# A change to a kernel

A Trainium2 kernel in Tile for eight cores. Each change is traced through the code before it is run; then its result is given, and at the end why.

## The inputs

From the reference program:

~~~python
kernel_name = 'mk_seq_preln_d1_jaxref_r8_961147'
_drawn_inputs = setup_float32
def setup_float32(seed: int=0):
    np.random.seed(seed)
    _w = jnp.asarray
    def _L0_attn_setup():
        import jax, jax.numpy as jnp
        import numpy as np
        import math
        B, S, DM = (1, 256, 512)
        H, HKV, HD = (32, 8, 128)
        EPS = 1e-06
        NEG_INF = -1e+30
        def _alibi_slopes(n_heads: int) -> np.ndarray:
            start = 2 ** (-2 ** (-(math.log2(n_heads) - 3)))
            return np.array([start * start ** i for i in range(n_heads)], dtype=np.float32)
        def _rmsnorm(t, w):
            tf = t.astype(jnp.float32)
            inv = jax.lax.rsqrt(jnp.mean(tf * tf, axis=-1, keepdims=True) + EPS)
            return (tf * inv * w).astype(t.dtype)
        key = jax.random.key(0)
        ks = jax.random.split(key, 5)
        std = 0.02
        return {'x': jax.random.normal(ks[0], (B, S, DM), dtype=jnp.float32), 'Wq': jax.random.normal(ks[1], (H * HD, DM), dtype=jnp.float32) * std, 'Wk': jax.random.normal(ks[2], (HKV * HD, DM), dtype=jnp.float32) * std, 'Wv': jax.random.normal(ks[3], (HKV * HD, DM), dtype=jnp.float32) * std, 'Wo': jax.random.normal(ks[4], (H * HD, DM), dtype=jnp.float32).T * (std / math.sqrt(2 * 32)), 'q_norm_w': jnp.ones((HD,), dtype=jnp.float32), 'k_norm_w': jnp.ones((HD,), dtype=jnp.float32)}
    _L0_attn_in = _L0_attn_setup()
    def _L0_ffn_setup():
        import jax, jax.numpy as jnp
        import numpy as np
        ALPHA = 32
        R = 16
        SCALING = ALPHA / R
        key = jax.random.key(0)
        k1, k2, k3, k4 = jax.random.split(key, 4)
        B_, S, D = (4, 256, 512)
        H, r, O = (8, R, 512)
        x = jax.random.normal(k1, (B_, S, D), dtype=jnp.float32)
        A = jax.random.normal(k2, (H, r, D), dtype=jnp.float32) * 0.02
        Bm = jax.random.normal(k3, (H, O, r), dtype=jnp.float32) * 0.02
        Wr = jax.random.normal(k4, (H, D), dtype=jnp.float32) * 0.02
        br = jnp.zeros((H,), dtype=jnp.float32)
        return {'x': x, 'A': A, 'B': Bm, 'Wr': Wr, 'br': br}
    _L0_ffn_in = _L0_ffn_setup()
    _d = {'L0_attn_x': _L0_attn_in['x'], 'L0_attn_Wq': _L0_attn_in['Wq'], 'L0_attn_Wk': _L0_attn_in['Wk'], 'L0_attn_Wv': _L0_attn_in['Wv'], 'L0_attn_Wo': _L0_attn_in['Wo'], 'L0_attn_q_norm_w': _L0_attn_in['q_norm_w'], 'L0_attn_k_norm_w': _L0_attn_in['k_norm_w'], 'L0_ffn_A': _L0_ffn_in['A'], 'L0_ffn_B': _L0_ffn_in['B'], 'L0_ffn_Wr': _L0_ffn_in['Wr'], 'L0_ffn_br': _L0_ffn_in['br']}
    _x0 = _d['L0_attn_x']
    _d['L0_attn_x'] = jax.random.normal(jax.random.fold_in(jax.random.key(0), 1), (2, 1024, 512), dtype=_x0.dtype)
    del _x0
    return _d
def setup_float32(seed=0):
    import zlib
    import numpy as np
    out = dict(_drawn_inputs(seed))
    spreads = {'L0_attn_q_norm_w': (1.0, 0.6), 'L0_attn_k_norm_w': (1.0, 0.6), 'L0_ffn_br': (0.0, 0.1)}
    factors = {'L0_attn_Wq': 3.269, 'L0_attn_Wk': 3.268}
    for name, (base, spread) in spreads.items():
        noise = np.random.default_rng([zlib.crc32(name.encode()), seed]).standard_normal(out[name].shape)
        drawn = base * np.exp(spread * noise) if base else spread * noise
        out[name] = jnp.asarray(drawn.astype(out[name].dtype))
    for name, factor in factors.items():
        out[name] = (out[name] * factor).astype(out[name].dtype)
    return out
def setup_inputs():
    return {k: jnp.asarray(v).astype(jnp.bfloat16) for k, v in setup_float32(0).items()}
~~~

## The kernel

This version passes the check below.

~~~python
import math
import numpy as np
from concourse import mybir
import concourse.bass as bass
from concourse.kernels.custom_comms.mesh import (
    tile_mesh_allgather_device,
    tile_mesh_reducescatter_device,
)
A = mybir.AluOpType
ET = mybir.EngineType
F = mybir.ActivationFunctionType
AX = mybir.AxisListType
BF = mybir.dt.bfloat16
F32 = mybir.dt.float32
GROUPS = [list(range(8))]
ALL = ("core_a", "core_b", "hbm")
B, S, D, HD, NH = 2, 1024, 512, 128, 4
CSHIFT = 8.0
NBINS = 44
PIECES = [(0, 0, 8), (1, 5, 3), (1, 2, 3), (1, 0, 2)]
FFN = [[0], [1], [3, 2]]
ROW = {0: 0, 1: 0, 3: 0, 2: 16 * PIECES[3][2]}
ROWS = [sum(16 * PIECES[k][2] for k in ks) for ks in FFN]
OF = {k: g for g, ks in enumerate(FFN) for k in ks}
UNITS = [(0, [h]) for h in range(NH)]
UNITS += [(1, [0, 1]), (1, [2, 3]), (2, [0, 1]), (2, [2, 3]), (3, [0, 1, 2, 3])]
TH = 13
def input_shard_spec():
    return {
        "L0_attn_Wq": (ALL, None),
        "L0_attn_Wk": (ALL, None),
        "L0_attn_Wv": (ALL, None),
        "L0_attn_Wo": (None, ALL),
    }
def _slopes():
    start = 2 ** (-2 ** (-(math.log2(32) - 3)))
    return np.array([start * start**i for i in range(32)], dtype=np.float32)
def merge(*streams):
    items = []
    for k, (st, lo, hi) in enumerate(streams):
        for i, f in enumerate(st):
            items.append((lo + (hi - lo) * (i + 0.5) / len(st), k, i, f))
    for _, _, _, f in sorted(items, key=lambda t: t[:3]):
        f()
def kernel(tc, ins, outs):
    nc = tc.nc
    x, out = ins["L0_attn_x"], outs[0]
    V, SC, PE, GP = nc.vector, nc.scalar, nc.tensor, nc.gpsimd
    negsl = np.ascontiguousarray(
        np.broadcast_to(-_slopes().reshape(8, 1, NH), (8, 128, NH)).astype(np.float32)
    )
    sl_dram = nc.inline_tensor(negsl, name="neg_slopes")
    id_dram = nc.inline_tensor(np.eye(128, dtype=np.float32), name="ident_f32")
    with (
        tc.sbuf_pool(name="const", bufs=1) as cp,
        tc.sbuf_pool(name="big", bufs=1) as big,
        tc.psum_pool(name="ps", bufs=1) as pp,
        tc.sbuf_pool(name="wk", bufs=2) as wk,
        tc.sbuf_pool(name="fin", bufs=2) as fin,
    ):
        xT = big.tile([128, 4, 2048], BF, name="xT")
        wT = big.tile([128, 4, 768], BF, name="wT")
        wTc = big.tile([128, 4, 768], BF, name="wTc")
        woT = big.tile([128, NH, D], BF, name="woT")
        qkT = [big.tile([128, 5, S], BF, name=f"qkT{b}") for b in range(B)]
        vext = [big.tile([128, 8, 130], BF, name=f"vext{b}") for b in range(B)]
        aT = [big.tile([128, NH, S], BF, name=f"aT{b}") for b in range(B)]
        dec = [big.tile([128, S], BF, name=f"dec{h}") for h in range(NH)]
        def one(shape, dt, name):
            return pp.tile(shape, dt, name=name, tag="one", bufs=4)
        turn = [0]
        def two(name):
            turn[0] ^= 1
            return pp.tile([128, S], F32, name=name, tag=f"sp{turn[0]}")
        SC.preload_act_table_set("natural_log_exp_and_others")
        xf = x[:, :, :].rearrange("b s d -> (b s) d")
        def load_x(t):
            nc.sync.dma_start_transpose(
                out=xT[:, :, t * 256 : (t + 1) * 256], in_=xf[t * 256 : (t + 1) * 256, :]
            )
        nc.sync.dma_start_transpose(out=wT[:, :, 0:512], in_=ins["L0_attn_Wq"][:, :])
        load_x(0)
        nc.sync.dma_start_transpose(out=wT[:, :, 512:640], in_=ins["L0_attn_Wk"][:, :])
        nc.sync.dma_start_transpose(out=wT[:, :, 640:768], in_=ins["L0_attn_Wv"][:, :])
        for t in range(1, 8):
            load_x(t)
        delta = cp.tile([128, S], F32, name="delta")
        GP.iota(delta[:], pattern=[[1, S]], base=0, channel_multiplier=-1, allow_small_or_imprecise_dtypes=True)
        GP.tensor_scalar_max(out=delta[:, 0:128], in0=delta[:, 0:128], scalar1=0.0)
        pid = nc.gpsimd.partition_id()
        pid_sp = nc.sync.partition_id()
        nsl = cp.tile([128, NH], F32, name="nsl")
        GP.dma_start(out=nsl[:], in_=sl_dram[bass.ds(pid, 1), :, :].rearrange("o p h -> (o p) h"))
        ident_f = cp.tile([128, 128], F32, name="ident_f")
        nsl_e = cp.tile([128, NH], F32, name="nsl_e")
        V.tensor_scalar(out=nsl_e[:], in0=nsl[:], scalar1=128e-6 / math.sqrt(128.0), scalar2=None, op0=A.mult)
        SC.dma_start(out=ident_f[:], in_=id_dram[:, :])
        wqk = cp.tile([128, 2, 128], BF, name="wqk")
        SC.dma_start(out=wqk[:, 0, :], in_=ins["L0_attn_q_norm_w"][:].unsqueeze(0).to_broadcast([128, 128]))
        SC.dma_start(out=wqk[:, 1, :], in_=ins["L0_attn_k_norm_w"][:].unsqueeze(0).to_broadcast([128, 128]))
        ident = cp.tile([128, 128], BF, name="ident")
        V.tensor_copy(ident[:], ident_f[:])
        meanm = cp.tile([128, 128], BF, name="meanm")
        V.memset(meanm[:], 1.0 / 512)
        ones = cp.tile([128, 1], BF, name="ones")
        V.memset(ones[:], 1.0 / 512)
        wq_w = cp.tile([128, 128], BF, name="wq_w")
        V.tensor_tensor(out=wq_w[:], in0=wqk[:, 0, :], in1=wqk[:, 1, :], op=A.mult)
        for b in range(B):
            GP.memset(vext[b][:, :, 128:130], 1.0)
        eps5 = cp.tile([128, 1], F32, name="eps5")
        V.memset(eps5[:], 1e-5)
        cbias = cp.tile([128, 1], F32, name="cbias")
        V.memset(cbias[:], CSHIFT)
        def decay(h):
            SC.activation(dec[h][:], delta[:], F.Exp, bias=cbias[:], scale=nsl[:, h : h + 1])
            GP.affine_select(
                out=dec[h][:, 0:128], in_=dec[h][:, 0:128], pattern=[[1, 128]],
                compare_op=A.is_ge, fill=0.0, base=0, channel_multiplier=-1,
            )
        awT = cp.tile([128, 4, 136], BF, name="awT")
        bT = cp.tile([128, D], BF, name="bT")
        xoT = [cp.tile([128, 4, M], BF, name=f"xoT{g}") for g, M in enumerate(ROWS)]
        vare = cp.tile([128, 16], F32, name="vare")
        rstd = cp.tile([128, 16], F32, name="rstd")
        EXS = math.sqrt(128.0) / 128e-6
        NT = 64 + NBINS + 1
        chk = cp.tile([128, NT], F32, name="chk")
        rls, acc = chk[:, 0:64], chk[:, 64 : 64 + NBINS]
        V.memset(chk[:], 1.0)
        lim = cp.tile([128, NT], F32, name="lim")
        V.memset(lim[:, 0:64], math.exp(10.0 - CSHIFT))
        V.memset(lim[:, 64 : 64 + NBINS], math.exp(62.0 + CSHIFT))
        V.memset(lim[:, 64 + NBINS : NT], math.exp(13.0))
        ones_f = cp.tile([128, 128], F32, name="ones_f")
        V.memset(ones_f[:], 1.0)
        bin_no = [0]
        def center(lo, hi):
            mp = one([128, 512], F32, "mean_ps")
            for c in range(4):
                PE.matmul(mp[:, 0 : hi - lo], lhsT=meanm[:], rhs=wT[:, c, lo:hi], start=c == 0, stop=c == 3)
            mb = wk.tile([128, 512], BF, name="mb")
            SC.activation(mb[:, 0 : hi - lo], mp[:, 0 : hi - lo], F.Copy)
            for c in range(4):
                V.tensor_tensor(out=wTc[:, c, lo:hi], in0=wT[:, c, lo:hi], in1=mb[:, 0 : hi - lo], op=A.subtract)
        def warm(n):
            wp = one([128, 128], F32, "warm_ps")
            for _ in range(n):
                PE.matmul(wp[:], lhsT=meanm[:], rhs=meanm[:], start=True, stop=True)
        xsq = {}
        def squares(eng, lo, hi, cs=range(4)):
            if lo not in xsq:
                xsq[lo] = wk.tile([128, 4, (hi - lo) * 128], BF, name="xsq", bufs=3)
            c0, c1 = cs[0], cs[-1] + 1
            xg = xT[:, c0:c1, lo * 128 : hi * 128]
            if eng is SC:
                SC.activation(xsq[lo][:, c0:c1, :], xg, F.Square)
            else:
                eng.tensor_tensor(out=xsq[lo][:, c0:c1, :], in0=xg, in1=xg, op=A.mult)
        def stats_mm(lo, hi, st):
            n = hi - lo
            for t in range(n):
                tok = slice((lo + t) * 128, (lo + t + 1) * 128)
                for c in range(4):
                    PE.matmul(st[:, t : t + 1], lhsT=xT[:, c, tok], rhs=ones[:], start=c == 0, stop=c == 3)
                for c in range(4):
                    PE.matmul(
                        st[:, n + t : n + t + 1], lhsT=xsq[lo][:, c, t * 128 : (t + 1) * 128], rhs=ones[:], start=c == 0, stop=c == 3
                    )
        def stats_post(lo, hi, st):
            n = hi - lo
            m2 = wk.tile([128, 4], F32, name="m2")
            SC.activation(m2[:, 0:n], st[:, 0:n], F.Square)
            V.scalar_tensor_tensor(out=vare[:, lo:hi], in0=st[:, n : 2 * n], scalar=1e-5, in1=m2[:, 0:n], op0=A.add, op1=A.subtract)
        def stats_fin(lo, hi):
            n = hi - lo
            lnv = wk.tile([128, 4], F32, name="lnv")
            SC.activation(lnv[:, 0:n], vare[:, lo:hi], F.Ln)
            SC.activation(rstd[:, lo:hi], lnv[:, 0:n], F.Exp, scale=-0.5)
        def qkv_ps(T):
            if T % 2 == 0 and T < TH:
                ps = two("qkv_ps")
                return ps[:, 0:512], ps[:, 512:768], ps[:, 0:640], ps[:, 768:800]
            return one([128, 512], F32, "pq")[:], one([128, 256], F32, "pk")[:], None, None
        def qkv_mm(T, ps, lo, hi):
            for c in range(4):
                PE.matmul(ps, lhsT=xT[:, c, T * 128 : (T + 1) * 128], rhs=wTc[:, c, lo:hi], start=c == 0, stop=c == 3)
        def qkv(T):
            ps = qkv_ps(T)
            qkv_mm(T, ps[0], 0, 512)
            qkv_mm(T, ps[1], 512, 768)
            return ps
        tiles = {}
        us, sqs = {}, {}
        def qkv_evac(T):
            pq, pk, pqk, _ = tiles[T]
            u = us[T] = wk.tile([128, 640], BF, name="u", bufs=5)
            if pqk is not None:
                SC.activation(u[:], pqk, F.Copy)
            else:
                SC.activation(u[:, 0:512], pq, F.Copy)
                SC.activation(u[:, 512:640], pk[:, 0:128], F.Copy)
        def qkv_square(T):
            sq = sqs[T] = wk.tile([128, 5, 128], BF, name="sq", bufs=3)
            uh = us[T][:].rearrange("p (h d) -> p h d", h=5)
            GP.tensor_tensor(out=sq[:, 0:2], in0=uh[:, 0:2], in1=uh[:, 0:2], op=A.mult)
            V.tensor_tensor(out=sq[:, 2:5], in0=uh[:, 2:5], in1=uh[:, 2:5], op=A.mult)
        def qkv_v(T):
            SC.activation(vext[T // 8][:, T % 8, 0:128], tiles[T][1][:, 128:256], F.Copy, scale=rstd[:, T : T + 1])
        shs, sss, rr = {}, {}, {}
        def qkv_half(T):
            sh = shs[T] = wk.tile([128, 5, 64], BF, name="sh", bufs=3)
            V.tensor_tensor(out=sh[:], in0=sqs[T][:, :, 0:64], in1=sqs[T][:, :, 64:128], op=A.add)
        def qkv_sum(T):
            ss = sss[T] = wk.tile([128, 5], F32, name="ss", bufs=3)
            V.tensor_reduce(out=ss[:], in_=shs[T][:], axis=AX.X, op=A.add)
        def qkv_ln(T):
            r = rr[T] = wk.tile([128, 5], F32, name="r", bufs=3)
            SC.activation(r[:], sss[T][:], F.Ln, bias=vare[:, T : T + 1], scale=1.0 / 128e-6)
        def qkv_r(T):
            SC.activation(rr[T][:], rr[T][:], F.Exp, scale=-0.5)
        def qkv_norm(T):
            b, bt = T // 8, T % 8
            u, r = us[T], rr[T]
            qkn = u
            uq, uk = u[:, 0:512].rearrange("p (h d) -> p h d", h=4), u[:, 512:640]
            GP.tensor_tensor(out=uk, in0=uk, in1=r[:, 4:5].to_broadcast([128, 128]), op=A.mult)
            V.tensor_tensor(out=uq, in0=uq, in1=r[:, 0:4].unsqueeze(2).to_broadcast([128, 4, 128]), op=A.mult)
            GP.tensor_tensor(out=uk, in0=uk, in1=wq_w[:], op=A.mult)
            nc.sync.dma_start_transpose(out=qkT[b][:, :, bt * 128 : (bt + 1) * 128], in_=qkn[:])
        xo = [cp.tile([M, D], BF, name=f"xo{g}") for g, M in enumerate(ROWS)]
        a_nat = cp.tile([128, D], BF, name="a_nat")
        wr_nat = cp.tile([8, D], BF, name="wr_nat")
        b_nat = cp.tile([128, 4, 8, 16], BF, name="b_nat")
        br_t = cp.tile([128, 8], BF, name="br_t")
        def load_b(c):
            nc.sync.dma_start(
                out=b_nat[:, c],
                in_=ins["L0_ffn_B"][:, c * 128 : (c + 1) * 128, :].rearrange("h o r -> o h r"),
            )
        def load_xo(k):
            b, f0, nf = PIECES[k]
            src = x[b, f0 * 128 : (f0 + nf) * 128, :].rearrange("(f s p) d -> s p f d", s=8, p=16)
            nc.sync.dma_start(
                out=xo[OF[k]][ROW[k] : ROW[k] + 16 * nf, :], in_=src[bass.ds(pid_sp, 1), :, :, :].rearrange("o p f d -> (o p) f d")
            )
        loads = [
            *[lambda c=c: load_b(c) for c in range(4)],
            *[lambda k=k: load_xo(k) for k in range(len(PIECES))],
            lambda: nc.sync.dma_start(out=br_t[:], in_=ins["L0_ffn_br"][:].unsqueeze(0).to_broadcast([128, 8])),
            lambda: nc.sync.dma_start_transpose(out=woT[:], in_=ins["L0_attn_Wo"][:, :]),
            lambda: nc.sync.dma_start(out=wr_nat[:], in_=ins["L0_ffn_Wr"][:, :]),
            lambda: nc.sync.dma_start(out=a_nat[:], in_=ins["L0_ffn_A"][:, :, :].rearrange("h r d -> (h r) d")),
        ]
        def ffn_center():
            am = wk.tile([128, 2], F32, name="am", bufs=1)
            V.tensor_reduce(out=am[:, 0:1], in_=a_nat[:], axis=AX.X, op=A.add)
            V.tensor_reduce(out=am[0:8, 1:2], in_=wr_nat[:], axis=AX.X, op=A.add)
            V.tensor_scalar(out=am[:, 0:1], in0=am[:, 0:1], scalar1=1.0 / 512, scalar2=None, op0=A.mult)
            V.tensor_scalar(out=am[0:8, 1:2], in0=am[0:8, 1:2], scalar1=1.0 / 512, scalar2=None, op0=A.mult)
            V.tensor_scalar(out=a_nat[:], in0=a_nat[:], scalar1=am[:, 0:1], scalar2=None, op0=A.subtract)
            V.tensor_scalar(out=wr_nat[:], in0=wr_nat[:], scalar1=am[0:8, 1:2], scalar2=None, op0=A.subtract)
        def prep_a():
            tp = one([128, 4, 136], BF, "tp")
            for c in range(4):
                PE.transpose(tp[:, c, 0:128], a_nat[:, c * 128 : (c + 1) * 128], ident[:])
                PE.transpose(tp[:, c, 128:136], wr_nat[:, c * 128 : (c + 1) * 128], ident[0:8, 0:8])
            V.tensor_copy(awT[:], tp[:])
        def prep_b():
            tp = one([128, 512], BF, "tp")
            for c in range(4):
                PE.transpose(tp[:, c * 128 : (c + 1) * 128], b_nat[:, c].rearrange("p h r -> p (h r)"), ident[:])
            V.tensor_copy(bT[:], tp[:])
        def prep_x(k):
            M = ROWS[k]
            tp = one([128, 4, M], BF, "tp")
            for c in range(4):
                PE.transpose(tp[:, c, :], xo[k][:, c * 128 : (c + 1) * 128], ident[0:M, 0:M])
            V.tensor_copy(xoT[k][:], tp[:])
        def bins_of(units):
            bins = []
            for u in sorted(units, key=lambda u: (-u[2], u[0], u[1])):
                for bn in bins:
                    if sum(v[2] for v in bn) + u[2] <= S:
                        bn.append(u)
                        break
                else:
                    bins.append([u])
            return bins
        def att_scores(k, hs, P):
            b, f0, nf = PIECES[k]
            ilo, ihi = f0 * 128, (f0 + nf) * 128
            units = [(h, jb, ihi - max(ilo, 128 * jb)) for h in hs for jb in range(f0 + nf)]
            def do(gi, bn):
                sp = two("sp")
                off = 0
                pos = []
                for h, jb, n in bn:
                    pos.append(off)
                    done = 0
                    while done < n:
                        w = min(n - done, 512 - (off + done) % 512)
                        PE.matmul(
                            sp[:, off + done : off + done + w],
                            lhsT=qkT[b][:, 4, jb * 128 : (jb + 1) * 128],
                            rhs=qkT[b][:, h, ihi - n + done : ihi - n + done + w],
                            start=True, stop=True,
                        )
                        done += w
                    off += n
                e = wk.tile([128, S], BF, name="e", bufs=3)
                nb = bin_no[0]
                bin_no[0] += 1
                SC.activation(e[:, 0:off], sp[:, 0:off], F.Exp, scale=EXS, accum_out=acc[:, nb : nb + 1])
                pt = wk.tile([128, S], BF, name=f"pt{gi}")
                for (h, jb, n), o in zip(bn, pos):
                    x0 = ihi - n - 128 * jb
                    (GP if k == 0 and gi == 3 and hs != [0] else V).tensor_tensor(out=pt[:, o : o + n], in0=e[:, o : o + n], in1=dec[h][:, x0 : x0 + n], op=A.mult)
                    P[h, jb] = (pt, o, ihi - n)
            return [lambda gi=gi, bn=bn: do(gi, bn) for gi, bn in enumerate(bins_of(units))]
        def att_values(k, hs, P):
            b, f0, nf = PIECES[k]
            res = []
            on = {}
            def grp(h, u0):
                if u0 == f0:
                    on[h] = wk.tile([128, 8 if b == 0 else 3, 128], BF, name=f"on{b}", bufs=2 if b == 0 else 4)
                ibs = list(range(u0, min(u0 + 3, f0 + nf)))
                pv = one([128, 3, 129], F32, "pv")
                for u, ib in enumerate(ibs):
                    for jb in range(ib + 1):
                        pt, o, i0 = P[h, jb]
                        c0 = o + ib * 128 - i0
                        PE.matmul(pv[:, u, :], lhsT=pt[:, c0 : c0 + 128], rhs=vext[b][:, jb, 0:129], start=jb == 0, stop=jb == ib)
                n = len(ibs)
                rl = rls[:, (b * 4 + h) * 8 + u0 : (b * 4 + h) * 8 + u0 + n]
                V.reciprocal(rl, pv[:, 0:n, 128])
                V.tensor_tensor(
                    out=on[h][:, u0 - f0 : u0 - f0 + n, :], in0=pv[:, 0:n, 0:128],
                    in1=rl.unsqueeze(2).to_broadcast([128, n, 128]), op=A.mult,
                )
            def tr(h):
                if b == 0 and h < 3:
                    nc.sync.dma_start_transpose(
                        out=aT[b][:, h, :].rearrange("p (t q) -> p t q", t=8), in_=on[h][:].rearrange("p t d -> p (t d)")
                    )
                    return
                tp = one([128, S], BF, "tpa")
                for f in range(nf):
                    PE.transpose(tp[:, f * 128 : (f + 1) * 128], on[h][:, f, :], ident[:])
                dst = aT[b][:, h, f0 * 128 : (f0 + nf) * 128]
                if b == 0:
                    V.tensor_copy(dst, tp[:, 0 : nf * 128])
                else:
                    SC.activation(dst, tp[:, 0 : nf * 128], F.Copy)
            for i, h in enumerate(hs):
                for u0 in range(f0, f0 + nf, 3):
                    res.append(lambda h=h, u0=u0: grp(h, u0))
            return res, [lambda h=h: tr(h) for h in hs]
        parts, reds = {}, {}
        part3 = cp.tile([128, PIECES[3][2], D + 2], BF, name="part3")
        V.memset(part3[:, :, D : D + 2], 0.0)
        def proj(k):
            b, f0, nf = PIECES[k]
            def do(f):
                if f == 0:
                    parts[k] = part3 if k == 3 else fin.tile([128, nf, D], BF, name=f"part{min(k, 1)}", bufs=1 + min(k, 1))
                wp = one([128, D], F32, "wp")
                for h in range(NH):
                    PE.matmul(wp[:], lhsT=aT[b][:, h, (f0 + f) * 128 : (f0 + f + 1) * 128], rhs=woT[:, h, :], start=h == 0, stop=h == 3)
                if f % 2 == 0:
                    SC.activation(parts[k][:, f, 0:D], wp[:], F.Copy)
                else:
                    V.tensor_copy(parts[k][:, f, 0:D], wp[:])
            def rs():
                g = OF[k]
                w = D + 2 if g == 2 else D
                if g not in reds:
                    reds[g] = fin.tile([ROWS[g], w], BF, name=f"red{g}", bufs=1)
                dst = reds[g][ROW[k] : ROW[k] + 16 * nf, 0 : D + 2 if k == 3 else D]
                tile_mesh_reducescatter_device(
                    tc, dst, parts[k][:], "R (S p) f n -> S (p f) n", replica_groups=GROUPS, op=A.add
                )
            return [lambda f=f: do(f) for f in range(nf)] + [rs]
        st = {}
        def ffn_a(g):
            M = ROWS[g]
            red = reds[g]
            tp = one([128, 4, M], BF, "tpf")
            for c in range(4):
                PE.transpose(tp[:, c, :], red[:, c * 128 : (c + 1) * 128], ident[0:M, 0:M])
            rT = fin.tile([128, 4, M], BF, name="rT")
            SC.activation(rT[:], tp[:], F.Copy)
            x1 = fin.tile([M, D], F32, name="x1")
            V.tensor_tensor(out=x1[:], in0=red[:, 0:D], in1=xo[g][:], op=A.add)
            bs = fin.tile([M, 6], F32, name="bs")
            V.bn_stats(out=bs[:], in_=x1[:])
            mv = fin.tile([M, 2], F32, name="mv")
            V.bn_aggr(out=mv[:], in_=bs[:])
            rs = fin.tile([M, 1], F32, name="rs")
            SC.activation(rs[:], mv[:, 1:2], F.Ln, bias=eps5[0:M, :])
            SC.activation(rs[:], rs[:], F.Exp, scale=-0.5)
            st[g] = (rT, rs, x1)
        def ffn_b(g):
            M = ROWS[g]
            rT, rs, x1 = st[g]
            lp = one([128, 8 + M], F32, "lp")
            for n_, t_ in enumerate((xoT[g], rT)):
                for c in range(4):
                    PE.matmul(lp[0:M, 0:8], lhsT=t_[:, c, :], rhs=awT[:, c, 128:136], start=n_ + c == 0, stop=n_ == 1 and c == 3)
            for n_, t_ in enumerate((xoT[g], rT)):
                for c in range(4):
                    PE.matmul(lp[:, 8 : 8 + M], lhsT=awT[:, c, 0:128], rhs=t_[:, c, :], start=n_ + c == 0, stop=n_ == 1 and c == 3)
            low = fin.tile([128, M], F32, name="low")
            SC.activation(low[:], lp[:, 8 : 8 + M], F.Copy)
            lg = fin.tile([M, 8], F32, name="lg")
            V.scalar_tensor_tensor(out=lg[:], in0=lp[0:M, 0:8], scalar=rs[:], in1=br_t[0:M, :], op0=A.mult, op1=A.add)
            nm = fin.tile([M, 1], F32, name="nm")
            V.tensor_reduce(out=nm[:], in_=lg[:], axis=AX.X, op=A.max, negate=True)
            es = fin.tile([M, 8, 16], BF, name="es")
            sm = fin.tile([M, 1], F32, name="sme")
            SC.activation(es[:], lg[:].unsqueeze(2).to_broadcast([M, 8, 16]), F.Exp, bias=nm[:], accum_out=sm[:])
            rc = fin.tile([M, 1], F32, name="rc")
            V.reciprocal(rc[:], sm[:])
            V.tensor_scalar(out=rc[:], in0=rc[:], scalar1=rs[:], scalar2=256.0, op0=A.mult, op1=A.mult)
            st[g] = (low, es, rc, x1)
        def ffn_c(g):
            M = ROWS[g]
            low, es, rc, x1 = st[g]
            et = one([128, M], BF, "et")
            PE.transpose(et[:], es[:].rearrange("p h r -> p (h r)"), ident[0:M, 0:M])
            loT = fin.tile([128, M], BF, name="loT")
            V.tensor_tensor(out=loT[:], in0=low[:], in1=et[:], op=A.mult)
            st[g] = (loT, rc, x1)
        def ffn_d(g):
            M = ROWS[g]
            loT, rc, x1 = st[g]
            fp = one([M, D], F32, "fp")
            PE.matmul(fp[:], lhsT=loT[:], rhs=bT[:], start=True, stop=True)
            y = fin.tile([M, D], BF, name="y")
            V.scalar_tensor_tensor(out=y[:], in0=fp[:], scalar=rc[:], in1=x1[:], op0=A.mult, op1=A.add)
            ev = fin.tile([M, 8, D], BF, name="ev")
            tile_mesh_allgather_device(tc, ev[:], y[:], "R P F -> S P R F", replica_groups=GROUPS)
            for k in FFN[g]:
                b, f0, nf = PIECES[k]
                dst = out[b, f0 * 128 : (f0 + nf) * 128, :].rearrange("(f s p) d -> p f s d", s=8, p=16)
                (SC if k == 3 else nc.sync).dma_start(out=dst, in_=ev[ROW[k] : ROW[k] + 16 * nf])
        okp = []
        def guard_most():
            ok = wk.tile([128, NT + 64], F32, name="ok", bufs=1)
            V.tensor_tensor(out=ok[:, 0:NT], in0=chk[:], in1=lim[:], op=A.is_le)
            V.tensor_scalar(out=ok[:, NT:], in0=rls, scalar1=math.exp(-75.0), scalar2=None, op0=A.is_ge)
            for o in (0, NT):
                V.memset(last_piece(ok[:, o : o + 64]), 0.0)
            okc = wk.tile([128, 1], F32, name="okc")
            V.tensor_reduce(out=okc[:], in_=ok[:], axis=AX.X, op=A.add)
            okp.append(okc)
        def last_piece(t):
            return t.rearrange("p (b h u) -> p b h u", b=2, h=4)[:, 1, :, 0 : PIECES[3][2]]
        def guard_last():
            n = 4 * PIECES[3][2]
            ok = wk.tile([128, 2, 4, n // 4], F32, name="okl", bufs=1)
            V.tensor_scalar(out=ok[:, 0], in0=last_piece(rls), scalar1=math.exp(10.0 - CSHIFT), scalar2=None, op0=A.is_le)
            V.tensor_scalar(out=ok[:, 1], in0=last_piece(rls), scalar1=math.exp(-75.0), scalar2=None, op0=A.is_ge)
            okc = wk.tile([128, 1], F32, name="okc")
            V.tensor_reduce(out=okc[:], in_=ok[:].rearrange("p a h u -> p (a h u)"), axis=AX.X, op=A.add)
            okp.append(okc)
            cnt = one([128, 1], F32, "okp")
            for i, t in enumerate(okp):
                PE.matmul(cnt[:], lhsT=ones_f[:], rhs=t[:], start=i == 0, stop=i == 1)
            V.tensor_scalar(
                out=part3[:, 0, D : D + 2], in0=cnt[:].to_broadcast([128, 2]),
                scalar1=128.0 * (NT + 64) - 0.5, scalar2=None, op0=A.is_lt,
            )
        def read_guard():
            fi = fin.tile([1, 1], mybir.dt.int32, name="fi", bufs=1)
            V.tensor_scalar(out=fi[:], in0=reds[2][0:1, D : D + 1], scalar1=1.0, scalar2=None, op0=A.min)
            return fi
        def slow_tile(b, T, hs=range(NH)):
            n = (T + 1) * 128
            GP.iota(delta[:, 0:n], pattern=[[-1, n]], base=T * 128, channel_multiplier=1, allow_small_or_imprecise_dtypes=True)
            for h in hs:
                sp = two("sp")
                for lo in range(0, n, 512):
                    hi = min(lo + 512, n)
                    PE.matmul(sp[:, lo:hi], lhsT=qkT[b][:, h, T * 128 : n], rhs=qkT[b][:, 4, lo:hi], start=True, stop=True)
                z = wk.tile([128, S], F32, name="z", tag="xsq", bufs=3)
                V.scalar_tensor_tensor(out=z[:, 0:n], in0=delta[:, 0:n], scalar=nsl_e[:, h : h + 1], in1=sp[:, 0:n], op0=A.mult, op1=A.add)
                GP.affine_select(
                    out=z[:, n - 128 : n], in_=z[:, n - 128 : n], pattern=[[-1, 128]],
                    compare_op=A.is_ge, fill=-1e30, base=0, channel_multiplier=1,
                )
                nm = wk.tile([128, 1], F32, name="nmx")
                V.tensor_reduce(out=nm[:], in_=z[:, 0:n], axis=AX.X, op=A.max, negate=True)
                V.tensor_scalar(out=nm[:], in0=nm[:], scalar1=EXS, scalar2=None, op0=A.mult)
                p = wk.tile([128, S], BF, name="p", tag="e", bufs=3)
                SC.activation(p[:, 0:n], z[:, 0:n], F.Exp, bias=nm[:], scale=EXS)
                tp = one([128, S], BF, "tps")
                for j in range(T + 1):
                    PE.transpose(tp[:, j * 128 : (j + 1) * 128], p[:, j * 128 : (j + 1) * 128], ident[:])
                pT = wk.tile([128, S], BF, name="pT", tag="pt0", bufs=2)
                V.tensor_copy(pT[:, 0:n], tp[:, 0:n])
                pv = one([128, 129], F32, "pvs")
                for j in range(T + 1):
                    PE.matmul(pv[:], lhsT=pT[:, j * 128 : (j + 1) * 128], rhs=vext[b][:, j, 0:129], start=j == 0, stop=j == T)
                on = wk.tile([128, 128], BF, name="ons", tag="on1", bufs=4)
                rl = wk.tile([128, 1], F32, name="rlx")
                V.reciprocal(rl[:], pv[:, 128:129])
                V.tensor_scalar(out=on[:], in0=pv[:, 0:128], scalar1=rl[:], scalar2=None, op0=A.mult)
                tq = one([128, 128], BF, "tqs")
                PE.transpose(tq[:], on[:], ident[:])
                V.tensor_copy(aT[b][:, h, T * 128 : n], tq[:])
        def ffn(k):
            return [lambda f=f: f(k) for f in (ffn_a, ffn_b, ffn_c, ffn_d)]
        with tc.manual_schedule(engines={ET.PE, ET.Activation, ET.DVE, ET.Pool, ET.SP}):
            warm(34)
            center(0, 512)
            warm(8)
            tiles[0], tiles[1] = qkv_ps(0), qkv_ps(1)
            squares(V, 0, 2)
            decay(0)
            qkv_mm(0, tiles[0][0], 0, 512)
            decay(1)
            center(512, 768)
            decay(2)
            qkv_mm(1, tiles[1][0], 0, 512)
            stats_mm(0, 2, tiles[0][3])
            qkv_mm(0, tiles[0][1], 512, 768)
            stats_post(0, 2, tiles[0][3])
            stats_fin(0, 2)
            qkv_mm(1, tiles[1][1], 512, 768)
            squares(V, 2, 4)
            GROUP = {2: (2, 4), 4: (4, 8), 8: (8, 12), 12: (12, 16)}
            def step(T):
                if 2 <= T < 16:
                    tiles[T] = qkv_ps(T)
                    if T in GROUP:
                        stats_mm(*GROUP[T], tiles[T][3])
                    qkv_mm(T, tiles[T][0], 0, 512)
                    qkv_mm(T, tiles[T][1], 512, 768)
                if 2 <= T:
                    qkv_ln(T - 2)
                if T < 16:
                    qkv_evac(T)
                if 2 <= T:
                    qkv_r(T - 2)
                if 1 <= T <= TH:
                    qkv_v(T - 1)
                if TH <= T < 16:
                    qkv_v(T)
                if 1 <= T < 17:
                    qkv_half(T - 1)
                if T < 16:
                    qkv_square(T)
                if T in GROUP:
                    stats_post(*GROUP[T], tiles[T][3])
                    stats_fin(*GROUP[T])
                if 1 <= T < 17:
                    qkv_sum(T - 1)
                if 2 <= T:
                    qkv_norm(T - 2)
                if T == 1:
                    squares(V, 4, 8)
                if T in (5, 6, 7, 8):
                    squares(V, 12, 16, [T - 5])
                if T in (3, 4):
                    squares(V, 8, 12, range(T * 2 - 6, T * 2 - 4))
                if T == 7:
                    decay(3)
                if T == 2:
                    junk = wk.tile([128, 4, 128], BF, name="junk", tag="mb", bufs=2)
                    SC.activation(junk[:], wTc[:, :, 640:768], F.Square, accum_out=chk[:, 64 + NBINS : NT])
                if 6 <= T < 15:
                    loads[T - 6]()
            for T in range(TH):
                step(T)
            Ps = [{} for _ in UNITS]
            bins = att_scores(UNITS[0][0], UNITS[0][1], Ps[0])
            for T in range(TH, 16):
                step(T)
                if bins:
                    bins.pop(0)()
            for f in bins:
                f()
            step(16)
            step(17)
            for f in loads[9:]:
                f()
        with tc.manual_schedule(engines={ET.PE}):
            units = UNITS
            a0, b0, c0, d0 = ffn(0)
            a1, b1, c1, d1 = ffn(1)
            fills = {
                2: [([ffn_center], 0.25, 1)],
                3: [([prep_a, prep_b] + [lambda k=k: prep_x(k) for k in range(3)], 0.3, 1)],
                4: [(proj(0), 0.25, 0.75)],
                6: [(proj(1), 0.25, 0.9), ([a0], 0.15, 0.25), ([b0], 0.6, 0.7)],
                7: [([c0], 0, 0.1), ([d0], 0.4, 0.6)],
                8: [(proj(2), 0.25, 0.8), ([a1], 0.2, 0.3), ([b1], 0.7, 0.8), ([guard_most], 0.6, 0.7)],
            }
            left = []
            for n, (k, hs) in enumerate(units):
                vals, trs = att_values(k, hs, Ps[n])
                nxt = att_scores(units[n + 1][0], units[n + 1][1], Ps[n + 1]) if n + 1 < len(units) else []
                merge((vals, 0, 1), (nxt, 0, 1), (left, 0.12, 0.2), *fills.get(n, []))
                left = trs
            for f in left:
                f()
            p3 = proj(3)
            for f in [guard_last] + p3 + [c1, d1]:
                f()
            fa, fb, fc, fd = ffn(2)
            fa()
            fi = read_guard()
            for f in (fb, fc, fd):
                f()
            assert bin_no[0] <= NBINS
            unsafe = nc.values_load(fi[0:1, 0:1], min_val=0, max_val=1)
            with tc.If(unsafe != 0, preferred_fallthrough_block=False):
                for b in range(B):
                    for T in range(8):
                        slow_tile(b, T)
                V.memset(part3[:, :, D : D + 2], 0.0)
                reds.clear()
                for g, ks in enumerate(FFN):
                    for f in sum([proj(k) for k in ks], []) + ffn(g):
                        f()
~~~

## The check

Each version is built for the chip and then run in the instruction-level simulator with its race detector on. The run must end, and the outputs must be finite and agree with the reference within bounds. A version can fail by a data race, a semaphore race, a deadlock, NaN or inf, wrong values, a read of memory that it has not written, or a refusal by the build. The simulator fills memory that was never written with NaN and refuses most reads of bytes that still belong to an earlier tile. Tile gives a tile its slot at its first write; tiles of one tag take their slots in the order in which the code first writes them, while other ready work may be reordered; a deadlock over slots is found when the kernel is built.

## Change 1, to the kernel above

~~~diff
--- before.py
+++ after.py
@@ -24,7 +24,7 @@
 OF = {k: g for g, ks in enumerate(FFN) for k in ks}
 UNITS = [(0, [h]) for h in range(NH)]
 UNITS += [(1, [0, 1]), (1, [2, 3]), (2, [0, 1]), (2, [2, 3]), (3, [0, 1, 2, 3])]
-TH = 13
+TH = 11
 def input_shard_spec():
     return {
         "L0_attn_Wq": (ALL, None),
@@ -181,7 +181,8 @@
             if T % 2 == 0 and T < TH:
                 ps = two("qkv_ps")
                 return ps[:, 0:512], ps[:, 512:768], ps[:, 0:640], ps[:, 768:800]
-            return one([128, 512], F32, "pq")[:], one([128, 256], F32, "pk")[:], None, None
+            pq, pk = one([128, 512], F32, "pq"), one([128, 512], F32, "pk")
+            return pq[:], pk[:, 0:256], None, pk[:, 256:288]
         def qkv_mm(T, ps, lo, hi):
             for c in range(4):
                 PE.matmul(ps, lhsT=xT[:, c, T * 128 : (T + 1) * 128], rhs=wTc[:, c, lo:hi], start=c == 0, stop=c == 3)
@@ -530,7 +531,7 @@
             stats_fin(0, 2)
             qkv_mm(1, tiles[1][1], 512, 768)
             squares(V, 2, 4)
-            GROUP = {2: (2, 4), 4: (4, 8), 8: (8, 12), 12: (12, 16)}
+            GROUP = {2: (2, 4), 4: (4, 8), 8: (8, 12), 11: (12, 16)}
             def step(T):
                 if 2 <= T < 16:
                     tiles[T] = qkv_ps(T)
~~~

### Trace

1. The diff, in order.
 - `TH = 13` becomes `TH = 11`. This moves the switch of even T from tags `sp0`/`sp1` to tag `one`, the `qkv_v` schedule, and the point where score bins interleave.
 - `qkv_ps`: `pk` grows from [128, 256] to [128, 512] F32, and its columns 256:288 become the statistics area `ps[3]`.
 - `GROUP`: the key 12 for tokens (12, 16) becomes 11, so those statistics go into `tiles[11][3]`.

2. Shapes. 512 F32 is 2048 bytes, one PSUM bank. Tag `one` already holds `pq` at that size, with `bufs=4`, and `sp0`/`sp1` take 4 KiB each: 4 + 2·2 = 8 banks. The total is unchanged.

3. Which steps get which tiles. T = 0, 2, 4, 6, 8, 10 use `two`; T = 1, 3, 5, 7, 9 and 11 to 15 use `one`. GROUP keys 2, 4 and 8 are even and below 11, so they get `ps[:, 768:800]`. Key 11 gets `pk[:, 256:288]`. With n = 4, `stats_mm` writes columns 0..7 of it, inside the 32. No key meets a None.

4. Does `start` in one area spoil another in the `pk` bank? The PE order at T=11 is `stats_mm(12, 16, ...)`, then `pq`, then `pk[:, 0:256]`. Each statistics column is a closed chain of four matmuls before the next `start=c == 0`. The later `pk` chain clears the has_written bits of the bank but, as the Trainium skill's PSUM page states, not the data. The finished sums stay, and the `pk` chain itself is not interrupted. The readers `stats_post` (ScalarE, VectorE), `qkv_evac` (ScalarE) and `qkv_v` (ScalarE) touch this one tile, so Tile orders the bank between engines.

5. Are the inputs of the earlier statistics written? `squares(V, 12, 16, [T - 5])` runs at T = 5, 6, 7, 8 and writes c = 0, 1, 2, 3. All of `xsq[12]` precedes step 11. The tag `xsq` has three slots, first written for lo = 0, 2, 4, 8, 12; 12 replaces 2, whose reader was step 2. No later xsq tile arrives before step 11. `xT` columns for tiles 12..15 come from `load_x(6)` and `load_x(7)`.

6. The V conversions. T = 1..11 call `qkv_v(T - 1)`, giving 0..10; T = 11..15 call `qkv_v(T)`, giving 11..15. Each occurs once. At step 11, `qkv_v(11)` reads `rstd[:, 11]`, made by group (8, 12) at step 8. At step 12, `qkv_v(12)` reads `rstd[:, 12]`, written by `stats_fin(12, 16)` at the end of step 11. `qkv_ln(12)` needs `vare` only at step 14. All writes precede their reads.

7. Can tag `one` cycle? At T=11 `pk` is first written before `pq`, though created after it; slots go by first write, so this only exchanges positions. Tiles of T=9 release at `qkv_evac(9)` and `qkv_v(9)` in step 10. T=12 takes their slots. T=13 needs those of T=11: `qkv_evac(11)`, `qkv_v(11)` and `stats_post`, all in step 11. T=14 needs T=12, T=15 needs T=13, each finished inside its own step. ScalarE in step 11 waits in `stats_fin` on VectorE's `vare`, which follows `qkv_square(11)`, which needs the earlier `qkv_evac(11)`. Every wait points backwards in program order.

8. Score bins. Unit 0 has n = 1024, 896, ..., 128, packed as 1024; 896+128; 768+256; 640+384; 512: five bins. They are now popped at T = 11..15, one each. They read `qkT[0]` for all eight tiles; the last, T=7, is transposed by `qkv_norm(7)` at step 9, so the bin at step 11 has its writer before it. `dec[0]` is written before the loop.

9. Tags `sp0`/`sp1`: six toggles put T=8 in sp1 and T=10 in sp0. Bin 0 takes sp1, whose reader `qkv_v(8)` ran in step 9. Bin 1 in step 12 takes sp0, last read by `qkv_v(10)` in step 11. Does the changed toggle parity hurt later code? `two` only alternates, so each later tile waits for its predecessor on that tag. Tags `e` and `pt0`..`pt4` have the same order of uses; `bin_no` is unchanged.

10. The tail: steps 16 and 17 call no `qkv_v`, and finish half, sum, ln and norm for 14 and 15. `loads` keeps its own range 6..14, so `loads[9:]` is still exact.

11. Weighing: the riskiest new access is the statistics area sharing a bank with the V/K product of T=11. The order `stats_mm` before `qkv_mm`, with bits cleared and data kept, closes it. The forecast is that the version passes.

Verdict before the run: it passes the check (chance of passing: 91 in 100).

### Result

The version passed the check.

## Why change 1 passed

A near version read memory that it had not written, or went out of bounds:

~~~text
concourse.bass_interp.WorkerFailure: Worker process crashed during simulation: 1 (exit code 1), 2 (exit code 1), 3 (exit code 1), 4 (exit code 1), 5 (exit code 1), 6 (exit code 1), 7 (exit code 1), 8 (exit code 1)
Worker 1 raised RuntimeError: Attempt to read data for sbuf tensor rstd_171 (id: 37) accessed memory that's uninitialized
(The other workers' errors are in this exception's `raised`, and on stderr.)
~~~

From that version to this one:

~~~diff
--- before.py
+++ after.py
@@ -532,5 +532,5 @@
             qkv_mm(1, tiles[1][1], 512, 768)
             squares(V, 2, 4)
-            GROUP = {2: (2, 4), 4: (4, 8), 8: (8, 12), 12: (12, 16)}
+            GROUP = {2: (2, 4), 4: (4, 8), 8: (8, 12), 11: (12, 16)}
             def step(T):
                 if 2 <= T < 16:
~~~

The tightest place is the order inside `step(T)`: `qkv_v(T)`, which scales by `rstd[:, T : T + 1]`, is written before `stats_post` and `stats_fin` of the same step. With `TH = 11`, the branch `if TH <= T < 16` calls `qkv_v(12)` in step 12. Its column must therefore be complete by step 11, and `11: (12, 16)` does that: `stats_fin(12, 16)` writes columns 12 to 15 at the end of step 11.

The near version kept `12: (12, 16)`. There step 12 reads column 12 before `stats_fin(12, 16)` is issued. The message names `rstd_171` as uninitialized. It gives no column; column 12 is likely, since `qkv_v` is the only reader of `rstd` and columns 0 to 11 are written by step 8. In the kernel with `TH = 13`, `qkv_v(12)` first ran in step 13, after step 12's statistics.

Key 11 is odd, so its sums need `pk[:, 256:288]`. They share a bank with the later V/K product; its `start` clears bits, not data, per the Trainium skill's PSUM page. `squares(V, 12, 16, ...)` ended at step 8.

The rule, from the code, is that an instruction written before a producer does not wait for it; the message confirms it.

On a chip. No chip run of this version is shown, and a pass in the simulator leaves that open.

The trace in hindsight. The forecast was right. Step 6 decided it: `rstd[:, 12]` is "written by `stats_fin(12, 16)` at the end of step 11", before `qkv_v(12)`. Step 7 is false in "`qkv_evac(9)` and `qkv_v(9)` in step 10": `qkv_evac(9)` runs in step 9, only `qkv_v(9)` in step 10. Step 10 is false in "finish half, sum, ln and norm for 14 and 15": half and sum of tile 14 run in step 15; steps 16 and 17 run them only for 15. Neither changes the outcome. The pass settles, at the build and in the simulator, the doubts over the shared `pk` bank, the slots of tag `one` and the changed `sp0`/`sp1` parity. No step rested on a left-out line.

To carry over. When a threshold such as `TH` moves a consumer to an earlier pipeline step, check the statement order inside that step and confirm that the statistics it scales by were produced in an earlier step, not later in the same one.
